# A change to a kernel

A Trainium2 kernel in raw Bass. Each change is traced through the code before it is run; then its result is given, and at the end why.

## The inputs

From the reference program:

~~~python
kernel_name = 'mk_seq_postln_d1_jaxref_r8_17b564'
~~~

The reference program's inputs, by name, type and shape:

~~~text
L0_attn_x: float32 [16, 512, 128]
L0_attn_Wz: float32 [128, 256]
L0_attn_Win: float32 [128, 648]
L0_attn_Wzg: float32 [256, 512]
L0_attn_Wout: float32 [512, 128]
L0_attn_dt_bias: float32 [8]
L0_attn_A_log: float32 [8]
L0_attn_D_param: float32 [8]
L0_ffn_P_w: float32 [64, 128]
L0_ffn_U1: float32 [12, 64]
L0_ffn_U2: float32 [12, 64]
L0_ffn_U3: float32 [12, 64]
L0_ffn_W1: float32 [12, 512, 128]
L0_ffn_W2: float32 [12, 128, 512]
L0_ffn_b2: float32 [12, 128]
~~~

## The kernel

This version passes the check below. Parts that the changes do not touch are left out, as marked.

~~~python
from contextlib import ExitStack
import numpy as np
import concourse.bass as bass
from concourse import mybir
F32 = mybir.dt.float32
F32R = mybir.dt.float32r
I32 = mybir.dt.int32
U32 = mybir.dt.uint32
ALU = mybir.AluOpType
ACT = mybir.ActivationFunctionType
AX = mybir.AxisListType
P = 128
D = 128
NB, T = 16, 512
NC = T // P
H, HD, NS = 8, 64, 64
NQ = H // 2
DI = H * HD
DZ = 2 * D
NK = DZ // P
E, TOPK = 12, 3
HID = 512
NH = HID // P
NG = E * D // T
EG = E // NG
NR = 3
DTROW = 64
DWROW = 32
GROUPS = (2, 2, 2, 2, 2, 2, 2, 2)
GR = len(GROUPS)
FIRST = tuple(sum(GROUPS[:g]) for g in range(GR + 1))
GB = max(GROUPS)
TT = GB * NC
WP = 2 * HID
ROUND = 1.5 * 2.0 ** 23
def tiles_of(g):
    return -(-((TOPK * GROUPS[g] * T + E * (P - 1)) // P) // 4) * 4
TG = max(tiles_of(g) for g in range(GR))
QUADS = [tiles_of(g) // 4 for g in range(GR)]
TILE0 = [sum(tiles_of(k) for k in range(g)) for g in range(GR + 1)]
XGL, HST, HBL, XPS, IDX, DWN, XQ = 2, 2, 2, 2, 3, 6, 2
LOROW = 32
LN_EPS = 1e-5
MIX_USES = (
# ... lines 45 to 57 left out
MIX_USE = {u[0]: n for n, u in enumerate(MIX_USES)}
NX = 3
class Product:
    def __init__(self, sem, name, counts, step=1):
        self.sem, self.name, self.step = sem, name, step
        self.before = [sum(counts[:u]) for u in range(len(counts) + 1)]
        self.done = 0
    def value(self, u, k=None):
        if u < 0:
            return 0
        return (self.before[u + 1] if k is None else self.before[u] + k) * self.step
def layer_program(nc, x, Wz, Win, Wzg, Wout, dt_bias, A_log, D_param, P_w, U1T, U2T, U3T, W1T, W2T, b2, out):
    ctx = ExitStack()
    with ctx:
        at = {}
        def sb(name, shape, dt=F32):
            at[name] = nc.sbuf_base
            return ctx.enter_context(nc.sbuf_tensor(name, shape, dt))
        def over(name, shape, dt, offset):
            return nc.alloc_sbuf_tensor_at(name, shape, dt, offset=offset)
# ... lines 78 to 100 left out
        CT = sb("CT", [P, T])
# ... lines 102 to 118 left out
        Xde = Wt[:, :, :].rearrange("p a b -> p (a b)")[:, 0:(NC - 1) * DI].rearrange("p (c n) -> p c n", c=NC - 1)
        silu_hi = over("silu_hi", [P, NK, T], F32R, at["S"])
        silu_lo = [over("silu_lo0", [P, T], F32R, at["ctd"])[:, :], over("silu_lo1", [P, T], F32R, at["yt"])[:, :]]
        x1g = sb("x1g", [P, GB, NC, D])
        x1T = yt[:, :]
# ... lines 124 to 154 left out
        zeros = arena[:, 6 * T:8 * T]
        xgl = [arena[:, i * T:(i + 1) * T].rearrange("p (j d) -> p j d", j=4) for i in range(XGL)]
        hst = [arena[:, (2 + i) * T:(3 + i) * T] for i in range(HST)]
        hbl = [arena[:, (4 + i) * T:(5 + i) * T] for i in range(HBL)]
# ... lines 159 to 163 left out
        xs = nc.dram_tensor("xs", (TG * P, D), F32, kind="Internal").ap()
        hs = [nc.dram_tensor(f"hs{i}", (TG * P, HID), F32, kind="Internal").ap() for i in range(2)]
        xbs = nc.dram_tensor("xbs", (NB, T, D), F32, kind="Internal").ap()
        xb = [ctx.enter_context(nc.psum_tensor(f"mix_bank{n}", [P, T], F32)) for n in range(NX)]
        turn_bank = ctx.enter_context(nc.psum_tensor("turn_bank", [P, T], F32))
        tp = [turn_bank[:, i * 2 * P:(i + 1) * 2 * P] for i in range(2)]
        hbank = ctx.enter_context(nc.psum_tensor("in_bank", [P, T], F32))
        yb = [ctx.enter_context(nc.psum_tensor(f"out_bank{n}", [P, T], F32)) for n in range(2)]
        rb = ctx.enter_context(nc.psum_tensor("row_bank", [P, T], F32))
        prods = {}
        def product(name, n, step=1):
            prods[name] = Product(ctx.enter_context(nc.semaphore(name)), name, [n] * NB, step)
        def group_product(name, counts, step=1):
            prods[name] = Product(ctx.enter_context(nc.semaphore(name)), name, counts, step)
        for name, n in dict(
# ... lines 179 to 184 left out
            ps_rank=1, rk_v=1, rk=1, run=1, ps_dwT=1, dwT=1, ps_b2=1, xb=1,
            gelu=NC, ps_tg=NC, g_hi=NC, g_lo=NC, ps_y=NC * NG, comb=NC * (E + 1), ln2_v=7, ln2_s=2, o=1,
        ).items():
            product(name, n)
        product("x_in", 1, 16)
        pairs_in = [2 * sum(QUADS)]
        tiles = [tiles_of(g) for g in range(GR)]
        for name, counts in dict(
            run_v=[n - 1 for n in GROUPS], ps_cnt=[1] * GR, pos_v=[12] * GR, pos=[1] * GR, tab_v=[3] * GR, tab=[1] * GR,
            scaled=[n * NC * TOPK for n in GROUPS], ps_tx=pairs_in, x_hi=pairs_in, x_lo=pairs_in, ps_h=tiles, h_out=tiles,
        ).items():
            group_product(name, counts)
        sems = {n: ctx.enter_context(nc.semaphore("set_" + n)) for n in
# ... lines 198 to 201 left out
        def wait(eng, name, b, k=None):
            p = prods[name]
            v = p.value(b, k)
            seen = waited.setdefault(id(eng), {})
            if v <= 0 or seen.get(name, 0) >= v:
                return
            seen[name] = v
            eng.wait_ge(p.sem, v)
        def landed(eng, name, n, size, each=1):
            if n < 0:
                return
            slot = f"{name}{n % size}"
            v = 16 * each * (n // size + 1)
            seen = waited.setdefault(id(eng), {})
            if seen.get(slot, 0) >= v:
                return
            seen[slot] = v
            eng.wait_ge(sems[slot], v)
        def alone(eng):
            eng.nop(nofuse=True)
        def sig(name, ins):
            p = prods[name]
            p.done += 1
            ins.then_inc(p.sem, p.step)
        def link(eng, name, b, ins, count):
            count[0] += 1
            sig(name, ins)
            wait(eng, name, b, count[0])
        def mm3(ps, pairs, start=True, stop=True, before=lambda j: None):
            last = None
            n = len(pairs)
            for j, (s_hi, s_lo, m_hi, m_lo) in enumerate(pairs):
                before(j)
                nc.tensor.matmul(ps, s_hi, m_hi, start=start and j == 0, stop=False)
                nc.tensor.matmul(ps, s_hi, m_lo, start=False, stop=False)
                last = nc.tensor.matmul(ps, s_lo, m_hi, start=False, stop=stop and j == n - 1)
            return last
        def mix_bank(b, use):
            n = MIX_USE[use]
            if n >= NX:
                before, owner = n - NX, b
            else:
                before, owner = max(m for m in range(len(MIX_USES)) if m % NX == n), b - 1
            _, reader, k = MIX_USES[before]
            wait(nc.tensor, reader, owner, k)
            return xb[n % NX]
        def bank_of(use):
            return xb[MIX_USE[use] % NX]
        tok = lambda c: slice(c * P, (c + 1) * P)
        PE, DVE, AC, PO, SP = nc.tensor, nc.vector, nc.scalar, nc.gpsimd, nc.sync
        NW = 2 * E
        CASTS = 9 + NC
        RING = 4
# ... lines 255 to 257 left out
        def w_tile(k):
            if k < E:
                return W1T[:, k, :], w1v[:, k, 0, :], w1v[:, k, 1, :], ring[:, k % RING, :]
            kc, g = divmod(k - E, NG)
            cols = slice(g * T, (g + 1) * T)
            return W2T[kc * P:(kc + 1) * P, cols], w2_hi[:, kc, cols], w2_lo[:, kc, cols], ring[:, k % RING, :]
# ... lines 264 to 354 left out
        def neg_a_ready(eng):
            if eng is AC:
                AC.wait_ge(sems["decay_par"], 48)
                AC.activation(neg_a[:, :], neg_a[:, :], ACT.Exp).then_inc(sems["alog"], 1)
            if eng is DVE:
                DVE.wait_ge(sems["alog"], 1)
                DVE.tensor_scalar(neg_a[:, :], neg_a[:, :], -1.0, None, ALU.mult).then_inc(sems["chain"], 1)
        def router_product(eng):
            if eng is PE:
                PE.wait_ge(sems["small"], 16 * 6)
                PE.wait_ge(sems["pad"], 2)
                PE.matmul(rb[:, 0:NR * E], pw, ut[:, 0:NR * E], start=True, stop=True).then_inc(sems["ps_r"], 1)
            if eng is DVE:
                DVE.wait_ge(sems["ps_r"], 1)
                DVE.tensor_copy(router[:, :], rb[:, 0:NR * E]).then_inc(sems["router"], 1)
        def split_expert_weights(eng, ks):
            for k in ks:
                _, hi, lo, landing = w_tile(k)
                if eng is AC:
                    AC.wait_ge(sems[f"ring{k % RING}"], 16 * (k // RING + 1))
                    AC.copy(hi, landing).then_inc(sems["w_hi"], 1)
                if eng is (PO, DVE)[k % 2]:
                    eng.wait_ge(sems["w_hi"], k + 1)
                    eng.tensor_tensor(lo, landing, hi.bitcast(F32), ALU.subtract).then_inc(sems[f"w_lo{k % 2}"], 1)
        def expert_weights_ready(eng):
            if eng in (PE, DVE, AC, SP, PO):
                eng.wait_ge(sems["w_lo0"], NW // 2)
                eng.wait_ge(sems["w_lo1"], NW // 2)
                eng.wait_ge(sems["w_hi"], NW)
            if eng is PE:
                eng.wait_ge(sems["router"], 1)
# ... lines 386 to 427 left out
                def step(ins):
                    link(PO, "dt_v", b, ins, n)
                    alone(PO)
# ... lines 431 to 466 left out
        def mix_load_next(eng, b):
            if eng is SP:
                wait(SP, "ps_xT", b)
                wait(SP, "x1", b)
                sig("x_in", SP.dma_start(x_in[:, :, :], x_rows(b + 1)))
        def x_rows(b):
            return x[b].rearrange("(c p) d -> p c d", p=P)
# ... lines 474 to 532 left out
        RATES, RATES_LO = slice(0, H), slice(LOROW, LOROW + H)
        CUM, CUM_LO = slice(DTROW, DTROW + H), slice(DTROW + LOROW, DTROW + LOROW + H)
        def inner(rows, sl):
            return rows[sl, :].rearrange("p (c t) -> p c t", c=NC)[:, :, 1:P]
# ... lines 537 to 579 left out
        def mix_scores(eng, b):
# ... lines 581 to 598 left out
            if eng is PO:
                for c in range(NC - 1):
                    wait(PO, "ends", b)
                    wait(PO, "rk", b - 1)
                    wait(PO, "wgt", b - 1)
                    if b and place(b)[1] == 0:
                        wait(PO, "pos", place(b)[0] - 1)
                        wait(PO, "tab", place(b)[0] - 1)
# ... lines 607 to 611 left out
        def mix_states(eng, b):
            N = NQ * HD
            place = (("st01", 0, 1), ("st01", N, 1), ("st2", 0, 2))
            if eng is PE:
                for c, (use, at, _) in enumerate(place):
                    if c != 1:
                        wait(PE, "Xde", b, 2 if c == 0 else 3)
                        ps = mix_bank(b, use)
                    xv = Xde[:, c, :].rearrange("p (q j n) -> p j q n", j=2, n=HD)
                    for j in range(2):
                        last = PE.matmul(ps[j * NS:(j + 1) * NS, at:at + N].rearrange("p (q n) -> p q n", n=HD),
                                         B_tok[:, c, :], xv[:, j], start=True, stop=True)
                    if c > 0:
                        sig("ps_st", last)
            if eng is DVE:
                for c, (use, at, k) in enumerate(place):
                    ps = bank_of(use)[:, at:at + N]
                    wait(DVE, "ps_st", b, k)
                    wait(DVE, "ps_yq", b - 1)
                    wait(DVE, "ps_zg", b)
                    if c == 0:
                        sig("state", DVE.tensor_copy(S[:, 0, :], ps))
                    else:
                        wait(DVE, "state", b, c)
                        sig("st_tmp", DVE.tensor_tensor(
# ... lines 637 to 640 left out
        def mix_decay(eng, b, h):
            q, j = divmod(h, 2)
            W = Wt[:, q % 2, j * T:(j + 1) * T]
            if eng is PE:
# ... lines 645 to 658 left out
        def mix_from_start(eng, b, q):
# ... lines 660 to 665 left out
            if eng is DVE:
                wait(DVE, "ps_decb", b, q + 1)
                wait(DVE, "BC", b)
                wait(DVE, "ps_zg", b)
                wait(DVE, "ps_yq", b if q >= 2 else b - 1, q - 1 if q >= 2 else None)
                sig("ctd", DVE.tensor_tensor(ctd[:, q % 2, :], bank_of(f"decb{q}")[:, 0:cols], CT[:, P:T], ALU.mult))
        def mix_y(eng, b, q):
            if eng is PE:
# ... lines 674 to 677 left out
                for c in range(NC):
                    for j in range(2):
                        h = 2 * q + j
                        at = j * T + c * P
                        PE.matmul(ps[j * HD:(j + 1) * HD, tok(c)], Xd[:, c, h * HD:(h + 1) * HD],
                                  Wt[:, q % 2, at:at + P], start=False, stop=False)
                wait(PE, "state", b)
                wait(PE, "ctd", b, q + 1)
# ... lines 686 to 697 left out
        def mix_out(eng, b):
            if eng is PE:
                wait(PE, "gated", b)
                ps = mix_bank(b, "out")
                for c in range(NC):
                    for q in range(NQ):
                        last = PE.matmul(ps[:, tok(c)], zg[:, q, tok(c)], wout[:, q, :], start=(q == 0), stop=(q == NQ - 1))
                sig("ps_out", last)
            if eng is DVE:
                wait(DVE, "ps_out", b)
                sig("v", DVE.tensor_tensor(x_in[:, :, :], bank_of("out")[:, :].rearrange("p (c d) -> p c d", c=NC),
                                           x_in[:, :, :], ALU.add))
# ... lines 710 to 744 left out
        def place(b):
            g = max(k for k in range(GR) if FIRST[k] <= b)
            return g, b - FIRST[g]
        def route_norm(eng, b):
            if eng is DVE:
                wait(DVE, "v", b)
            norm_stats(eng, b, "ln1", x_in)
            g, s = place(b)
            norm_apply(eng, b, "ln1", x_in, x1g[:, s, :, :], "x1", lambda: wait(DVE, "scaled", g - 1, TOPK * NC * (s + 1)))
# ... lines 754 to 767 left out
        def route_logits(eng, b):
            g, s = place(b)
            if eng is PE:
                wait(PE, "x1T", b)
                for c in range(NC):
                    last = PE.matmul(rb[:, c * P:c * P + NR * E], x1T[:, tok(c)], router[:, :], start=True, stop=True)
                sig("ps_lg", last)
            if eng is AC:
                wait(AC, "ps_lg", b)
                wait(AC, "dwr", b - 1)
                sig("lg", AC.copy(lg[:, :, :].rearrange("p (c r) e -> p c (r e)", c=NC),
                                  rb[:, :].rearrange("p (c n) -> p c n", c=NC)[:, :, 0:NR * E]))
        def route_weights(eng, b):
            g, s = place(b)
            G = NC * NR
# ... lines 783 to 829 left out
        def route_rank(eng, b):
# ... lines 831 to 845 left out
            if eng is DVE:
# ... lines 847 to 855 left out
                if s == 0:
                    wait(DVE, "ps_cnt", g - 1)
                    sig("run", DVE.tensor_reduce(run[:, :], by_expert, AX.X, ALU.add))
                else:
                    sig("run_v", DVE.tensor_reduce(run_new[:, :], by_expert, AX.X, ALU.add))
                    wait(DVE, "run_v", g, s)
                    wait(DVE, "run", b - 1)
                    sig("run", DVE.tensor_tensor(run[:, :], run[:, :], run_new[:, :], ALU.add))
        def route_rows(eng, b):
            if eng is PE:
                wait(PE, "dwr", b)
                wait(PE, "rk", b)
                alone(PE)
                for c in range(NC):
                    last = PE.transpose(rb[0:DWROW, tok(c)], dwpad[:, c, :], ident[:, :])
                sig("ps_dwT", last)
            if eng is AC:
                wait(AC, "ps_dwT", b)
                sig("dwT", AC.copy(dwT[:, :], rb[0:DWROW, :]))
# ... lines 875 to 888 left out
        def positions(eng, g):
            b = FIRST[g + 1] - 1
            nt = GROUPS[g] * NC
            if eng is PE:
# ... lines 893 to 898 left out
                def back(buf, by):
                    return buf[:, 8 - by:8 - by + E]
# ... lines 901 to 918 left out
                                             base[:, :].unsqueeze(1).to_broadcast([P, nt, E]), ALU.mult)
                link(DVE, "pos_v", g, last, n)
                link(DVE, "pos_v", g, DVE.tensor_reduce(pos_s[:, :, 0:nt], pos_e[:, :, 0:nt, :], AX.X, ALU.add), n)
                gathered(DVE, g - IDX)
                sig("pos", DVE.tensor_tensor(idx[:, g % IDX, :, 0:nt], pos_s[:, :, 0:nt], rk[:, :, 0:nt], ALU.add))
                m = [0]
                link(DVE, "tab_v", g, DVE.tensor_tensor(tab_e, iota_e[0:1, :].unsqueeze(2).to_broadcast([1, TG, E]),
                                                        cum_b[0:1, pad].unsqueeze(1).to_broadcast([1, TG, E]), ALU.is_ge), m)
                link(DVE, "tab_v", g, DVE.tensor_reduce(tab_f[:, :], tab_e, AX.X, ALU.add), m)
                link(DVE, "tab_v", g, DVE.tensor_scalar(tab_f[:, :], tab_f[:, :], float(E - 1), None, ALU.min), m)
                wait(DVE, "ps_h", g - 2)
                sig("tab", DVE.tensor_scalar(tab[:, g % 2, :], tab_f[:, :], float(WP), None, ALU.mult))
        def gathered(eng, g):
            if g >= 0:
                for n in range(FIRST[g + 1] * NC - HBL, FIRST[g + 1] * NC):
                    landed(eng, "hbl", n, HBL, TOPK)
        def slot_of(g, k, t):
            return bass.IndirectOffsetOnAxis(ap=idx[:, g % IDX, k, t:t + 1], axis=0)
        CLEARS = -(-TG // 8)
        def clear_slots(eng, n):
            if eng is SP:
                if n == 0:
                    SP.wait_ge(sems["zero_set"], 1)
                r0, r1 = n * 8 * P, min((n + 1) * 8 * P, TG * P)
                SP.dma_start(xs[r0:r1, :].rearrange("(j p) d -> p j d", p=P),
                             zeros[:, 0:r1 - r0].rearrange("p (j d) -> p j d", d=D)).then_inc(sems["zeroed"], 16)
        def zeroed(eng):
            eng.wait_ge(sems["zeroed"], 16 * CLEARS)
        def scale_x(eng, g, t):
            s = FIRST[g] * NC + t
            if eng is AC:
                if t == 0:
                    wait(AC, "x1", FIRST[g + 1] - 1)
                    wait(AC, "wgt", FIRST[g + 1] - 1)
                landed(AC, "xps", s - XPS, XPS, TOPK)
                for k in range(TOPK):
                    sig("scaled", AC.activation(xps[:, s % XPS, k, :], x1g[:, t // NC, t % NC, :], ACT.Copy, scale=wgt[:, k, t:t + 1]))
        def scatter_x(eng, g, t):
            s = FIRST[g] * NC + t
            if eng is PO:
                if t == 0:
                    wait(PO, "pos", g)
                    if g == 0:
                        zeroed(PO)
                    else:
                        for q in range(QUADS[g - 1] - XGL, QUADS[g - 1]):
                            landed(PO, "xgl", sum(QUADS[:g - 1]) + q, XGL)
                wait(PO, "scaled", g, TOPK * (t + 1))
                for k in range(TOPK):
                    PO.indirect_dma_start(out=xs[:, :], out_offset=slot_of(g, k, t), in_=xps[:, s % XPS, k, :],
                                          in_offset=None).then_inc(sems[f"xps{s % XPS}"], 16)
        def load_slots(eng, g, q):
            n = sum(QUADS[:g]) + q
            if eng is SP:
                if q == 0:
                    for s in range(FIRST[g + 1] * NC - XPS, FIRST[g + 1] * NC):
                        landed(SP, "xps", s, XPS, TOPK)
                if n >= XGL:
                    landed(SP, "xgl", n - XGL, XGL)
                    wait(SP, "ps_tx", 0, 2 * (n - XGL + 1))
                SP.dma_start(xgl[n % XGL], xs[q * T:(q + 1) * T, :].rearrange("(j p) d -> p j d", p=P)).then_inc(sems[f"xgl{n % XGL}"], 16)
        def turn_slots(eng, g, p):
            n = 2 * sum(QUADS[:g]) + p
            if eng is PE:
                landed(PE, "xgl", n // 2, XGL)
                wait(PE, "x_lo", 0, n - 1)
                for j in range(2):
                    last = PE.transpose(tp[n % 2][:, tok(j)], xgl[n // 2 % XGL][:, 2 * (n % 2) + j, :], ident[:, :])
                sig("ps_tx", last)
        def split_slots(eng, g, p):
            n = 2 * sum(QUADS[:g]) + p
            hi, lo = xq_hi[:, n % XQ, :], xq_lo[:, n % XQ, :]
            if eng is AC:
                wait(AC, "ps_tx", 0, n + 1)
                if p >= XQ:
                    wait(AC, "ps_h", g, 2 * (p - XQ) + 2)
                else:
                    wait(AC, "ps_h", g - 1, 4 * QUADS[g - 1] + 2 * (p - XQ) + 2 if g else None)
                sig("x_hi", AC.copy(hi, tp[n % 2]))
            if eng is DVE:
                wait(DVE, "x_hi", 0, n + 1)
                sig("x_lo", DVE.tensor_tensor(lo, tp[n % 2], hi.bitcast(F32), ALU.subtract))
        def expert_in(eng, g, j):
            n = 2 * sum(QUADS[:g]) + j // 2
            if eng is PE:
                if j == 0:
                    wait(PE, "tab", g)
                at = PE.value_load(tab[0:1, g % 2, j:j + 1], min_val=0, max_val=(E - 1) * WP)
                wait(PE, "x_lo", 0, n + 1)
                wait(PE, "h_out", g - 1 if j == 0 else g, None if j == 0 else j)
                ps, hi, lo = hbank[:, :], xq_hi[:, n % XQ, tok(j % 2)], xq_lo[:, n % XQ, tok(j % 2)]
                PE.matmul(ps, hi, w1[:, bass.ds(at, HID)], start=True, stop=False)
                PE.matmul(ps, hi, w1[:, bass.ds(at + HID, HID)], start=False, stop=False)
                sig("ps_h", PE.matmul(ps, lo, w1[:, bass.ds(at, HID)], start=False, stop=True))
        def evict_in(eng, g, j):
            v = TILE0[g] + j
            if eng is AC:
                wait(AC, "ps_h", g, j + 1)
                landed(AC, "hst", v - HST, HST)
                sig("h_out", AC.copy(hst[v % HST], hbank[:, :]))
        def store_in(eng, g, j):
            v = TILE0[g] + j
            if eng is SP:
                if j == 0:
                    gathered(SP, g - 2)
                wait(SP, "h_out", g, j + 1)
                SP.dma_start(hs[g % 2][j * P:(j + 1) * P, :], hst[v % HST]).then_inc(sems[f"hst{v % HST}"], 16)
        def gather_h(eng, g, t, k):
            n = FIRST[g] * NC + t
            if eng is PO:
                if t == 0 and k == 0:
                    for v in range(TILE0[g + 1] - HST, TILE0[g + 1]):
                        landed(PO, "hst", v, HST)
                if k == 0:
                    if n >= HBL:
                        wait(PO, "ps_tg", (n - HBL) // NC, (n - HBL) % NC + 1)
                else:
                    PO.wait_ge(sems[f"hbl{n % HBL}"], 16 * (TOPK * (n // HBL) + k))
                PO.indirect_dma_start(out=hbl[n % HBL], out_offset=None, in_=hs[g % 2][:, :], in_offset=slot_of(g, k, t),
                                      compute_op=ALU.add if k else ALU.bypass).then_inc(sems[f"hbl{n % HBL}"], 16)
        def expert_gelu(eng, g, t):
            n = FIRST[g] * NC + t
            if eng is AC:
                landed(AC, "hbl", n, HBL, TOPK)
                sig("gelu", AC.activation(hbl[n % HBL], hbl[n % HBL], ACT.Gelu))
        def combined(eng, n, m):
            if n >= 0:
                wait(eng, "comb", n // NC, n % NC * (E + 1) + (m + 1) * EG)
        def turn_hidden(eng, g, t):
            n = FIRST[g] * NC + t
            if eng is PE:
                wait(PE, "gelu", n // NC, n % NC + 1)
                combined(PE, n - 1, 1)
                for k in range(NH):
                    last = PE.transpose(yb[0][:, tok(k)], hbl[n % HBL][:, tok(k)], ident[:, :])
                sig("ps_tg", last)
        def split_hidden(eng, g, t):
            n = FIRST[g] * NC + t
            b, c = divmod(n, NC)
            if eng is AC:
                wait(AC, "ps_tg", b, c + 1)
                if n:
                    wait(AC, "ps_y", (n - 1) // NC, ((n - 1) % NC + 1) * NG)
                sig("g_hi", AC.copy(gt_hi[:, :], yb[0][:, :]))
            if eng is DVE:
                wait(DVE, "g_hi", b, c + 1)
                sig("g_lo", DVE.tensor_tensor(gt_lo[:, :], yb[0][:, :], gt_hi[:, :].bitcast(F32), ALU.subtract))
        def load_acc(eng, b):
            if eng is SP:
                if b == 0:
                    zeroed(SP)
                landed(SP, "ost", b - 2, 2)
                landed(SP, "xst", b, 1)
                SP.dma_start(acc[b % 2], xbs[b].rearrange("(c p) d -> p c d", p=P)).then_inc(sems[f"accl{b % 2}"], 16)
        def expert_out(eng, g, i):
            t, m = divmod(i, NG)
            n = FIRST[g] * NC + t
            b, c = divmod(n, NC)
            w = slice(m * T, (m + 1) * T)
            if eng is PE:
                wait(PE, "g_lo", b, c + 1)
                if m != 1:
                    combined(PE, *((n - 1, 2) if m == 0 else (n, 0)))
                sig("ps_y", mm3(yb[(m + 1) % 2][:, :], [(gt_hi[:, tok(k)], gt_lo[:, tok(k)], w2_hi[:, k, w], w2_lo[:, k, w])
                                                        for k in range(NH)]))
        def combine(eng, g, i):
            t, m = divmod(i, NG)
            n = FIRST[g] * NC + t
            b, c = divmod(n, NC)
            per = E + 1
            if eng is DVE:
                if c == 0 and m == 0:
                    landed(DVE, "accl", b, 2)
                wait(DVE, "ps_y", b, c * NG + m + 1)
                for s in range(EG):
                    e = m * EG + s
                    k = c * per + e
                    ps, wt, dst = yb[(m + 1) % 2][:, s * D:(s + 1) * D], dw2[:, b % DWN, c, e:e + 1], (acc[b % 2][:, c, :], acc_odd[:, :])[e % 2]
                    if e >= 2:
                        wait(DVE, "comb", b, k - 1)
                    if e == 1:
                        sig("comb", DVE.tensor_scalar(dst, ps, wt, None, ALU.mult))
                    else:
                        sig("comb", DVE.scalar_tensor_tensor(dst, ps, wt, dst, ALU.mult, ALU.add))
                if m == NG - 1:
                    wait(DVE, "comb", b, (c + 1) * per - 1)
                    sig("comb", DVE.tensor_tensor(acc[b % 2][:, c, :], acc[b % 2][:, c, :], acc_odd[:, :], ALU.add))
                    wait(DVE, "comb", b, (c + 1) * per)
                    if c == NC - 1:
                        norm_stats(DVE, b, "ln2", acc[b % 2])
        def finish_root(eng, b):
            if eng is AC:
                norm_stats(AC, b, "ln2", acc[b % 2])
        def finish(eng, b):
            norm_apply(eng, b, "ln2", acc[b % 2], acc[b % 2], "o", lambda: None)
            if eng is SP:
                wait(SP, "o", b)
                SP.dma_start(out[b].rearrange("(c p) d -> p c d", p=P), acc[b % 2]).then_inc(sems[f"ost{b % 2}"], 16)
        HOOKS = 21
        XS, LS = 10, 13
        DS, YS = 9, 18
        def due(at, span, n):
            return range(max(0, n * at // span), max(0, min(n, n * (at + 1) // span))) if at < span else range(0)
        def share(eng, b, i):
            now = b * HOOKS + i
            for g in range(GR):
                at, span, nt = now - FIRST[g + 1] * HOOKS, HOOKS * GROUPS[g], GROUPS[g] * NC
                d2, dy = at - span - DS + 5, at - span - YS
                jobs = nt * NG
                if at < 0 or dy > span + 8:
                    continue
                lin, tiles_in = at - LS, 4 * QUADS[g]
                if lin == -2:
                    for q in range(XGL):
                        load_slots(eng, g, q)
                if lin == -1:
                    turn_slots(eng, g, 0)
                if lin == 0:
                    split_slots(eng, g, 0)
                if 1 <= lin - 1 <= tiles_in:
                    evict_in(eng, g, lin - 2)
                if 0 <= lin - 1 < tiles_in:
                    expert_in(eng, g, lin - 1)
                    p, r = divmod(lin - 1, 2)
                    if p + 1 < 2 * QUADS[g]:
                        if r == 0:
                            turn_slots(eng, g, p + 1)
                        else:
                            split_slots(eng, g, p + 1)
                            if p % 2 == 0 and p // 2 + XGL < QUADS[g]:
                                load_slots(eng, g, p // 2 + XGL)
                if 2 <= lin - 1 <= tiles_in + 1:
                    store_in(eng, g, lin - 3)
                for k in reversed(range(TOPK)):
                    for t in due(d2 - k, span, nt):
                        if t % NC == 0 and k == 0:
                            load_acc(eng, FIRST[g] + t // NC)
                        gather_h(eng, g, t, k)
                for t in due(d2 - 4, span, nt):
                    expert_gelu(eng, g, t)
                for j in due(dy - 4, span, jobs):
                    if j % (NC * NG) == NC * NG - 1:
                        finish(eng, FIRST[g] + j // (NC * NG))
                for j in due(dy - 2, span, jobs):
                    if j % (NC * NG) == NC * NG - 1:
                        finish_root(eng, FIRST[g] + j // (NC * NG))
                if dy == -1 and g == 0:
                    turn_hidden(eng, 0, 0)
                if dy == 0 and g == 0:
                    split_hidden(eng, 0, 0)
                for j in due(dy - 1, span, jobs):
                    combine(eng, g, j)
                    if j % NG == NG - 1:
                        if j < jobs - 1:
                            split_hidden(eng, g, j // NG + 1)
                        elif g + 1 < GR:
                            split_hidden(eng, g + 1, 0)
                for j in due(dy, span, jobs):
                    expert_out(eng, g, j)
                    if j % NG == NG - 1:
                        if j < jobs - 1:
                            turn_hidden(eng, g, j // NG + 1)
                        elif g + 1 < GR:
                            turn_hidden(eng, g + 1, 0)
                for t in due(at - 1, XS, nt):
                    scatter_x(eng, g, t)
                for t in due(at, XS, nt):
                    scale_x(eng, g, t)
            if HOOKS <= now < HOOKS + CLEARS:
                clear_slots(eng, now - HOOKS)
        TAIL = 2 * HOOKS * GROUPS[-1] + YS + 8
        def body(eng, b):
            more = b + 1 < NB
            mix_silu_split(eng, b)
            mix_X(eng, b, range(1, NC))
            share(eng, b, 0)
            mix_rates(eng, b)
            mix_zg(eng, b)
            share(eng, b, 1)
            mix_scores(eng, b)
            share(eng, b, 2)
            mix_states(eng, b)
            mix_decay(eng, b, 0)
            share(eng, b, 3)
            for q in range(NQ):
                mix_from_start(eng, b, q)
                mix_decay(eng, b, 2 * q + 1)
                share(eng, b, 4 + 2 * q)
                if q < NQ - 1:
                    mix_decay(eng, b, 2 * q + 2)
                mix_y(eng, b, q)
                share(eng, b, 5 + 2 * q)
            mix_out(eng, b)
            share(eng, b, 12)
            route_norm(eng, b)
            share(eng, b, 13)
            if more:
                mix_load_next(eng, b)
            route_transpose(eng, b)
            share(eng, b, 14)
            route_logits(eng, b)
            if more:
                mix_x(eng, b + 1)
            share(eng, b, 15)
            route_weights(eng, b)
            if more:
                mix_dt(eng, b + 1)
                mix_bc(eng, b + 1)
            share(eng, b, 16)
            route_rank(eng, b)
            share(eng, b, 17)
            if more:
                mix_z(eng, b + 1)
            route_rows(eng, b)
            share(eng, b, 18)
            route_b2(eng, b)
            share(eng, b, 19)
            if more:
                mix_X(eng, b + 1, [0])
            if place(b)[1] == GROUPS[place(b)[0]] - 1:
                positions(eng, place(b)[0])
            share(eng, b, 20)
        def first_body(eng, b):
            mix_x(eng, b)
            neg_a_ready(eng)
            if eng is PE:
                PE.wait_ge(sems["wbdt"], 2)
            mix_dt(eng, b)
            if eng is PE:
                PE.wait_ge(sems["cast"], 7 + NC)
            mix_bc(eng, b)
            mix_z(eng, b)
            mix_silu_split(eng, b)
            mix_X(eng, b, range(NC))
            router_product(eng)
            mix_rates(eng, b)
            mix_zg(eng, b)
            mix_scores(eng, b)
            split_expert_weights(eng, range(0, 4))
            mix_states(eng, b)
            mix_decay(eng, b, 0)
            k = 4
            for q in range(NQ):
                mix_from_start(eng, b, q)
                mix_decay(eng, b, 2 * q + 1)
                split_expert_weights(eng, range(k, k + 2))
                if q < NQ - 1:
                    mix_decay(eng, b, 2 * q + 2)
                mix_y(eng, b, q)
                split_expert_weights(eng, range(k + 2, k + 4))
                k += 4
            split_expert_weights(eng, range(k, NW))
            mix_out(eng, b)
            expert_weights_ready(eng)
            route_norm(eng, b)
            mix_load_next(eng, b)
            route_transpose(eng, b)
            route_logits(eng, b)
            mix_x(eng, b + 1)
            route_weights(eng, b)
            mix_dt(eng, b + 1)
            mix_bc(eng, b + 1)
            route_rank(eng, b)
            mix_z(eng, b + 1)
            route_rows(eng, b)
            route_b2(eng, b)
            mix_X(eng, b + 1, [0])
        def program(eng):
            waited[id(eng)] = {}
            setup(eng)
            first_body(eng, 0)
            for b in range(1, NB):
                body(eng, b)
            for now in range(NB * HOOKS, NB * HOOKS + TAIL):
                share(eng, now // HOOKS, now % HOOKS)
            if eng is SP:
                for b in range(NB - 2, NB):
                    landed(SP, "ost", b, 2)
        block = ctx.enter_context(nc.Block())
        @block.sync
        def _(eng):
            program(SP)
        @block.tensor
        def _(eng):
            program(PE)
        @block.vector
        def _(eng):
            program(DVE)
        @block.scalar
        def _(eng):
            program(AC)
        @block.gpsimd
        def _(eng):
            program(PO)
        for p in prods.values():
            assert p.done == p.before[-1] - (p.name == "x_in"), (p.name, p.done, p.before[-1])
def kernel(L0_attn_x, L0_attn_Wz, L0_attn_Win, L0_attn_Wzg, L0_attn_Wout, L0_attn_dt_bias, L0_attn_A_log,
           L0_attn_D_param, L0_ffn_P_w, L0_ffn_U1, L0_ffn_U2, L0_ffn_U3, L0_ffn_W1, L0_ffn_W2, L0_ffn_b2):
    import concourse.bacc as bacc
    from concourse.bass_utils import run_bass_kernel_spmd
    lay = np.ascontiguousarray
    w2 = np.asarray(L0_ffn_W2)
    arrays = dict(
        x=lay(L0_attn_x), Wz=lay(L0_attn_Wz), Win=lay(L0_attn_Win), Wzg=lay(L0_attn_Wzg), Wout=lay(L0_attn_Wout),
        dt_bias=lay(L0_attn_dt_bias), A_log=lay(L0_attn_A_log), D_param=lay(L0_attn_D_param), P_w=lay(L0_ffn_P_w),
        U1T=lay(np.asarray(L0_ffn_U1).T), U2T=lay(np.asarray(L0_ffn_U2).T), U3T=lay(np.asarray(L0_ffn_U3).T),
        W1T=lay(np.asarray(L0_ffn_W1).transpose(2, 0, 1)),
        W2T=lay(w2.transpose(2, 0, 1).reshape(w2.shape[2], -1)),
        b2=lay(L0_ffn_b2),
    )
    nc = bacc.Bacc("TRN2", target_bir_lowering=False, num_devices=1)
    aps = [nc.dram_tensor("in_" + k, v.shape, mybir.dt.from_np(v.dtype), kind="ExternalInput").ap() for k, v in arrays.items()]
    res = nc.dram_tensor("result", (NB, T, D), F32, kind="ExternalOutput").ap()
    layer_program(nc, *aps, res)
    r = run_bass_kernel_spmd(nc, [{"in_" + k: v for k, v in arrays.items()}], core_ids=[0])
    return r.results[0]["result"]
~~~

## The check

Each version is built for the chip and then run in the instruction-level simulator with its race detector on. The run must end, and the outputs must be finite and agree with the reference within bounds. A version can fail by a data race, a semaphore race, a deadlock, NaN or inf, wrong values, a read of memory that it has not written, or a refusal by the build. The simulator fills memory that was never written with NaN and refuses most reads of bytes that still belong to an earlier tile.

## Change 1, to the kernel above

~~~diff
--- before.py
+++ after.py
@@ -1116,39 +1116,35 @@
                 SP.dma_start(out[b].rearrange("(c p) d -> p c d", p=P), acc[b % 2]).then_inc(sems[f"ost{b % 2}"], 16)
         HOOKS = 21
         XS, LS = 10, 13
-        DS, YS = 9, 18
+        YS, AHEAD = 18, 8
         def due(at, span, n):
             return range(max(0, n * at // span), max(0, min(n, n * (at + 1) // span))) if at < span else range(0)
         def share(eng, b, i):
             now = b * HOOKS + i
             for g in range(GR):
                 at, span, nt = now - FIRST[g + 1] * HOOKS, HOOKS * GROUPS[g], GROUPS[g] * NC
-                d2, dy = at - span - DS + 5, at - span - YS
+                dy = at - span - YS
+                d2 = dy + AHEAD
                 jobs = nt * NG
                 if at < 0 or dy > span + 8:
                     continue
-                lin, tiles_in = at - LS, 4 * QUADS[g]
-                if lin == -2:
+                j, tiles_in = at - LS, 4 * QUADS[g]
+                if j == -2:
                     for q in range(XGL):
                         load_slots(eng, g, q)
-                if lin == -1:
+                if j == -1:
                     turn_slots(eng, g, 0)
-                if lin == 0:
                     split_slots(eng, g, 0)
-                if 1 <= lin - 1 <= tiles_in:
-                    evict_in(eng, g, lin - 2)
-                if 0 <= lin - 1 < tiles_in:
-                    expert_in(eng, g, lin - 1)
-                    p, r = divmod(lin - 1, 2)
-                    if p + 1 < 2 * QUADS[g]:
-                        if r == 0:
-                            turn_slots(eng, g, p + 1)
-                        else:
-                            split_slots(eng, g, p + 1)
-                            if p % 2 == 0 and p // 2 + XGL < QUADS[g]:
-                                load_slots(eng, g, p // 2 + XGL)
-                if 2 <= lin - 1 <= tiles_in + 1:
-                    store_in(eng, g, lin - 3)
+                if 0 <= j < tiles_in:
+                    expert_in(eng, g, j)
+                    evict_in(eng, g, j)
+                    p, r = divmod(j, 2)
+                    if r == 0 and p + 1 < 2 * QUADS[g]:
+                        turn_slots(eng, g, p + 1)
+                        split_slots(eng, g, p + 1)
+                        if p % 2 == 0 and p // 2 + XGL < QUADS[g]:
+                            load_slots(eng, g, p // 2 + XGL)
+                    store_in(eng, g, j)
                 for k in reversed(range(TOPK)):
                     for t in due(d2 - k, span, nt):
                         if t % NC == 0 and k == 0:
@@ -1156,30 +1152,22 @@
                         gather_h(eng, g, t, k)
                 for t in due(d2 - 4, span, nt):
                     expert_gelu(eng, g, t)
-                for j in due(dy - 4, span, jobs):
-                    if j % (NC * NG) == NC * NG - 1:
-                        finish(eng, FIRST[g] + j // (NC * NG))
-                for j in due(dy - 2, span, jobs):
-                    if j % (NC * NG) == NC * NG - 1:
-                        finish_root(eng, FIRST[g] + j // (NC * NG))
+                for i in due(dy - 4, span, jobs):
+                    if i % (NC * NG) == NC * NG - 1:
+                        finish(eng, FIRST[g] + i // (NC * NG))
+                for i in due(dy - 2, span, jobs):
+                    if i % (NC * NG) == NC * NG - 1:
+                        finish_root(eng, FIRST[g] + i // (NC * NG))
                 if dy == -1 and g == 0:
                     turn_hidden(eng, 0, 0)
-                if dy == 0 and g == 0:
                     split_hidden(eng, 0, 0)
-                for j in due(dy - 1, span, jobs):
-                    combine(eng, g, j)
-                    if j % NG == NG - 1:
-                        if j < jobs - 1:
-                            split_hidden(eng, g, j // NG + 1)
-                        elif g + 1 < GR:
-                            split_hidden(eng, g + 1, 0)
-                for j in due(dy, span, jobs):
-                    expert_out(eng, g, j)
-                    if j % NG == NG - 1:
-                        if j < jobs - 1:
-                            turn_hidden(eng, g, j // NG + 1)
-                        elif g + 1 < GR:
-                            turn_hidden(eng, g + 1, 0)
+                for i in due(dy, span, jobs):
+                    expert_out(eng, g, i)
+                    combine(eng, g, i)
+                    if i % NG == NG - 1 and (i < jobs - 1 or g + 1 < GR):
+                        after = (g, i // NG + 1) if i < jobs - 1 else (g + 1, 0)
+                        turn_hidden(eng, *after)
+                        split_hidden(eng, *after)
                 for t in due(at - 1, XS, nt):
                     scatter_x(eng, g, t)
                 for t in due(at, XS, nt):
~~~

### Trace

1. The diff, hunk by hunk.
- Constants: `DS, YS = 9, 18` becomes `YS, AHEAD = 18, 8`, and `d2` changes from `at - span - DS + 5` to `dy + AHEAD`. This moves the hooks of `gather_h`, `load_acc` and `expert_gelu` (buffers `hbl`, `acc`, semaphores `hbl*`, `accl*`, `gelu`).
- First expert product: `lin` becomes `j`. `split_slots(eng, g, 0)` joins the hook of `turn_slots(eng, g, 0)`, `expert_in`, `evict_in` and `store_in` share one hook, and the next pair's turn, split and slot load sit together under `r == 0` (banks `turn_bank`, `in_bank`; buffers `xq_*`, `xgl`, `hst`).
- `finish` and `finish_root`: loop variable renamed.
- Second product: `split_hidden(eng, 0, 0)` moves to `dy == -1`; `combine` follows `expert_out` in the same hook; turn and split of the next tile follow together (banks `out_bank0/1`, buffers `gt_hi`, `gt_lo`).

2. Renames. Does reusing `i` harm `now`? `now = b * HOOKS + i` is evaluated before the group loop, and the parameter is not read again. `j` is now set once per group and no later loop overwrites it before `store_in`. Closed.

3. Sizes. With groups of 2, `tiles_of` is (3072 + 1524)//128 = 35, rounded up to 36, so `QUADS` = 9. `span` = 42, `nt` = 8, `jobs` = 24. `j` runs 0..35 at `at` 13..48.

4. Does the first product still hold together? Trip j = 0: PE waits `x_lo` 1, and the split of pair 0 was emitted at j = -1, after its turn. Then `evict_in` waits `ps_h` 1, and pair 1 is turned and split. The AC split has p' = 1 < XQ; for g = 0 it uses `wait(AC, "ps_h", -1, None)`, value 0.
Middle trip j = 10: p = 5, next pair 6. AC waits `ps_h` at 2*(6-2)+2 = 10, meaning tiles 0..9, which are earlier. p is odd, so no load.
At j = 24, p = 12: load q = 14//1 would be wrong arithmetic; p//2 + 2 = 8, the last quad. Its wait is `ps_tx` = 2*(8-2+1) = 14, pairs 0..13, and pair 13 was turned just above in the same hook.
Last trip j = 35: r = 1, nothing turned; the final pair 17 was turned at j = 32. No cycle here.

5. `turn_bank` holds both `tp` halves in one 2 KiB bank. The Trainium skill's PSUM page says two engines on one bank and quadrant collide even on disjoint columns. Can PE turn pair p+1 while AC or DVE reads pair p? On PE, `expert_in(j = 2p)` comes before that turn and waits `x_lo` n+1, which covers DVE's read of pair p; DVE in turn waited for `x_hi`. The read is finished before the turn. `in_bank` is likewise held by the wait on `h_out` j.

6. `out_bank`: `turn_hidden` waits `combined(PE, n - 1, 1)`, freeing bank 0; m = 0 waits `combined(n-1, 2)` and m = 2 waits `combined(n, 0)`, both for bank 1; m = 1 waits `g_lo`. The waits are inside the functions, so the moved calls kept them. The bank accesses stay ordered.

7. Is the gelu of a tile emitted before the turn that consumes it? `due(a, 42, 8)` yields t when 8*(a+1)//42 reaches t+1. At a = 0 the range is range(0, 0). t = 0 comes at a = 5 (48//42 = 1), t = 1 at a = 10 (88//42 = 2), and t = 7 at a = 41.
Before the change, `d2 = at - 46` and `dy = at - 60`, so `d2 = dy + 14`. `expert_gelu` at `d2 - 4 = 5` gave dy = -5, ahead of the turn at dy = -1.
After it, `d2 = dy + 8`, so `d2 - 4 = dy + 4`, and a = 5 falls at dy = 1. In group 0, `at` = 59 for dy = -1 and 61 for dy = 1; that is now = 101 and now = 103, both inside the loops.

8. What each queue holds at that point. At now = 101 PE gets `turn_hidden(eng, 0, 0)`, which does `wait(PE, "gelu", n // NC, n % NC + 1)`, value 1. In the same hook AC gets `split_hidden(eng, 0, 0)`, which does `wait(AC, "ps_tg", b, c + 1)`, value 1. The only increment of `ps_tg` to 1 is `sig("ps_tg", last)` in that turn on PE. The only increment of `gelu` to 1 is AC's `sig("gelu", AC.activation(...))`, traced on AC two hooks later, at now = 103.

9. Could AC pass its wait to reach the gelu? The wait is `eng.wait_ge(p.sem, v)` on AC's own instruction stream, and `seen` holds no earlier `ps_tg` value for AC, since tile 0 is the first. The Trainium skill's PSUM page gives the ScalarE queue as strict FIFO, so the later activation does not overtake it. AC waits for PE, PE waits for AC's later instruction: a closed cycle of two.

10. Is it only tile 0? `turn_hidden` for t+1 follows job 3t+2, at dy = 5 for t = 0. Gelu for t = 1 comes at a = 10, dy = 6, again late, here by one hook, with AC's split at dy = 5. The same inversion recurs, so the lead of 8 is short beyond the prologue as well.

11. Does something else fail sooner? The scatter, slot loads and first products of group 0 come before, and steps 4 and 5 found the waits they traced in the slot loads and first products intact. `gather_h` waits for `hst` landings and comes later than before, which only delays the reads. `store_in` of later groups waits through `gathered(SP, g - 2)`. Hidden helpers such as `norm_apply` and `route_rank` are left out in part and were not altered by the diff.

12. Weighing. The bank and slot accesses close. The two-engine cycle between `gelu` and `ps_tg` at tile 0 follows from program order alone, on every schedule, before any output is stored. The forecast is a run that stops with AC and PE waiting on each other.

Verdict before the run: it deadlocks (chance of passing: 3 in 100).

### Result

The version deadlocked.

~~~text
DeadlockException: Deadlock detected!
simulate(): machine quiescent with 19 timeline(s) still parked — deadlock:
  Core 0: ACT waits for PE, PE waits for ACT.
  Core 0: ACT is stuck at I-21551 (TensorCopy, kernel.py:1062): ps_tg (Sem166) is 0 and must be >= 1. PE I-3382 (Mat
~~~

## Trying a fix

Steps 7 to 9 found it: ACT's stuck TensorCopy, with `ps_tg` 0 and needing 1, is tile 0's `g_hi` copy; PE's entry is cut. Gelu needs `AHEAD` at least 11, since group g traces group g+1's turn first; `gather_h` permits at most 14, the former lead.

~~~diff
--- before.py
+++ after.py
@@ -1117,5 +1117,5 @@
         HOOKS = 21
         XS, LS = 10, 13
-        YS, AHEAD = 18, 8
+        YS, AHEAD = 18, 14
         def due(at, span, n):
             return range(max(0, n * at // span), max(0, min(n, n * (at + 1) // span))) if at < span else range(0)
~~~

Tile 0's gelu moves to dy = -5, before its turn at -1; the same lead covers later tiles and group boundaries. A gather stays behind the turn freeing its `hbl` slot, by one or two hooks, and starts at `at` 51, after the last store at 48. Every printed wait then refers to work traced earlier. The remaining risk is a left-out wait in `norm_stats`, because `combine` still runs one hook earlier; that seems small. Chance of passing: 90 in 100.

The patched version passed the check.

The pass confirms that merged hooks run once gelu leads the turn. The patched version was not run on a chip. It cures the fault but gives up the shorter lead: `dy + 14` is the old `d2`. By the same hook counts, 11 to 13 would keep part of it. "`gather_h` permits at most 14" is too strong: at 15 a gather can share its turn's hook, on another queue, which closes no cycle by itself. The `norm_stats` risk was a guess at left-out lines.

## Why change 1 failed

An engine's wait holds back everything later on its own stream, so a producer must be emitted ahead of any wait there that depends on its consumer. The rule comes from the code's in-order streams of waits; the PSUM page adds that ScalarE is strict FIFO. Before the change, `DS` kept gelu far enough ahead of turn and split. A chip would hang too, since both waits are real semaphore waits (not run).

The trace in hindsight. Step 7 decided it by running `due` by hand and placing tile 0's gelu against its turn; steps 8 and 9 closed the cycle. Recounted, the hooks in steps 7, 8 and 10 agree. The result settles the AC side; for PE it says only that PE waits for ACT. The patched version also carries the merged hooks that steps 4 to 6 closed, so the failure lay in the lead alone. Step 10 did not look at the group boundary, where group g's pass traces the next group's turn before that group's gelu, so the lead there has to be one hook longer. Step 11 set the left-out helpers aside as unaltered by the diff, without their lines.

To carry over. When a change shifts the hook at which a producer is emitted, compute the first and steady-state hook of producer and consumer with the real span, include the boundary between groups, and check that no wait ahead of the producer on its own engine needs what the consumer signals.
